# A change to a kernel

A Trainium2 kernel in raw Bass. Each change is traced through the code before it is run; then its result is given, and at the end why.

## The inputs

From the reference program:

~~~python
kernel_name = 'mk_perceiver_d2_seqx_r8_123c5b'
~~~

The reference program's inputs, by name, type and shape:

~~~text
x: float32 [64, 64, 128]
ctx_768: float32 [64, 128, 96]
mask_BxS2_bk0: bool [64, 128]
L0_xattn_ln_x_g: float32 [96]
L0_xattn_ln_x_b: float32 [96]
L0_xattn_ln_l_g: float32 [128]
L0_xattn_ln_l_b: float32 [128]
L0_xattn_qn_g: float32 [64]
L0_xattn_kn_g: float32 [64]
L0_xattn_Wq: float32 [128, 128]
L0_xattn_Wkv: float32 [256, 96]
L0_xattn_Wlkv: float32 [256, 128]
L0_xattn_Wo: float32 [128, 128]
L0_xattn_bo: float32 [128]
L0_attn_W_qkv: float32 [384, 128]
L0_ffn_ln_g: float32 [128]
L0_ffn_ln_b: float32 [128]
L0_ffn_bn_g: float32 [128]
L0_ffn_bn_b: float32 [128]
L0_ffn_bn_mean: float32 [128]
L0_ffn_bn_var: float32 [128]
L0_ffn_Wr: float32 [128, 8]
L0_ffn_br: float32 [8]
L0_ffn_W_down: float32 [8, 128, 64]
L0_ffn_b_down: float32 [8, 64]
L0_ffn_W_up: float32 [8, 64, 128]
L0_ffn_b_up: float32 [8, 128]
L1_xattn_Wq: float32 [128, 128]
L1_xattn_bq: float32 [128]
L1_xattn_Wk: float32 [96, 128]
L1_xattn_bk: float32 [128]
L1_xattn_Wv: float32 [96, 128]
L1_xattn_bv: float32 [128]
L1_xattn_Wo: float32 [128, 128]
L1_xattn_bo: float32 [128]
L1_attn_global_token: float32 [1, 1, 128]
L1_attn_qkv_w: float32 [384, 128]
L1_attn_proj_w: float32 [128, 128]
L1_attn_proj_b: float32 [128]
L1_ffn_router_w: float32 [8, 128]
L1_ffn_gate_w: float32 [8, 128, 256]
L1_ffn_gate_b: float32 [8, 256]
L1_ffn_up_w: float32 [8, 128, 256]
L1_ffn_up_b: float32 [8, 256]
L1_ffn_down_w: float32 [8, 256, 128]
L1_ffn_down_b: float32 [8, 128]
~~~

## The kernel

This version passes the check below. Parts that the changes do not touch are left out, as marked.

~~~python
from contextlib import ExitStack
import concourse.bass as bass
from concourse import mybir
ALU = mybir.AluOpType
ACT = mybir.ActivationFunctionType
F32 = mybir.dt.float32
BF16 = mybir.dt.bfloat16
U8 = mybir.dt.uint8
AX_X = mybir.AxisListType.X
P = 128
B, S, C = 64, 64, 128
TILES = B * S // P
M, CC = 128, 96
G = 4
GW = G * P
# ... lines 16 to 21 left out
HP, HD = 8, 8
SC0 = HD0 ** -0.5
SC1 = C ** -0.5
SC4 = 16 ** -0.5
SC5 = HD ** -0.5
E = 8
H0 = 64
CH0 = E * H0 // P
FC = 2
PAIR_TURNS = TILES // 2
GROUP_TURNS = GROUPS // 2
LNX_G, LNX_B, LNL_G, LNL_B, QN_G, KN_G, FLN_G, FLN_B, BN_G, BN_B, BN_M, BN_V, BQ4, BK4, GTOK = range(15)
# ... lines 34 to 41 stand in the diff
    with ExitStack() as stack:
        def sb(name, shape, dt=F32):
            return stack.enter_context(nc.sbuf_tensor(name, shape, dt))
        def sem(name):
            return stack.enter_context(nc.semaphore(name))
        def two(name):
            return [sem(f"{name}_{s}") for s in range(2)]
        bank = [[stack.enter_context(nc.psum_tensor(f"bank{s}{i}", [P, 512], F32)) for i in range(2)] for s in range(2)]
        wide = [stack.enter_context(nc.psum_tensor(f"wide{s}", [P, 2, 512], F32)) for s in range(2)]
        x_sb = sb("x_sb", [P, TILES * C])
        ctx_sb = sb("ctx_sb", [P, B * CC])
        feat_T = sb("feat_T", [P, TILES * P])
        stats = sb("stats", [P, TILES * 6])
        cstats = sb("cstats", [P, B * 6])
        mean = sb("mean", [P, TILES])
        rstd = sb("rstd", [P, TILES])
        cmean = sb("cmean", [P, B])
        crstd = sb("crstd", [P, B])
        st_a = sb("st_a", [P, B])
        st_b = sb("st_b", [P, B])
        st_c = sb("st_c", [P, B])
        st_d = sb("st_d", [P, B])
# ... lines 64 to 70 stand in the diff
        hm_sb = sb("hm_sb", [P, 2 * HP])
        sel2_sb = sb("sel2_sb", [2, P], BF16)
        qneg_sb = sb("qneg_sb", [1, P], BF16)
        e64_sb = sb("e64_sb", [1, 4 * (S + 1)], BF16)
        esel_sb = sb("esel_sb", [E, E * H0])
        mask_sb = sb("mask_sb", [2, TILES * M], U8)
        mneg = sb("mneg", [2, TILES * M], BF16)
# ... lines 78 to 85 left out
        wq4 = sb("wq4", [P, C])
        wk4 = sb("wk4", [CC, C])
        wv4 = sb("wv4", [CC, C])
        wo4 = sb("wo4", [P, 2, C])
        wqkv5 = sb("wqkv5", [P, 3 * C])
        wo5 = sb("wo5", [P, 2, C])
# ... lines 92 to 97 left out
        bq4s = sb("bq4s", [P, 1])
        def col(i):
            return cols_sb[:, i:i + 1]
        def pairs(name, shape, dt=F32):
            return [sb(f"{name}{s}", shape, dt) for s in range(2)]
        xn = pairs("xn", [P, G, C])
        xT = pairs("xT", [P, GW])
        xb = pairs("xb", [P, C])
        probs = pairs("probs", [P, HP, P])
        probsT = pairs("probsT", [P, HP, P])
        big = pairs("big", [P, 2, 2 * HP, S])
        sm = pairs("sm", [P, 64])
        sm2 = pairs("sm2", [P, 64])
        sm3 = pairs("sm3", [P, 64])
        loaded = sem("loaded")
        consts = sem("consts")
        vec = sem("vec")
        stat_var = sem("stat_var")
        stat_rstd = sem("stat_rstd")
        x_done = sem("x_done")
# ... lines 118 to 128 left out
        loaded_later = sem("loaded_later")
# ... lines 130 to 154 left out
        lg2 = sb("lg2", [B, E])
        ex = sb("ex", [B, E])
        pick = sb("pick", [B, E])
        coef = sb("coef", [B, E])
        coefT = sb("coefT", [E, B])
        cspr = sb("cspr", [P, CH0 * B])
        hr = [bigf[s].rearrange("p (c n) -> p c n", c=CH0) for s in range(2)]
        ctok = [flat[0][s][0:E, 0:GW] for s in range(2)]
        ctxT_s = pairs("ctxT_s", [CC, 2 * M])
        kT4 = pairs("kT4", [P, 2 * M])
# ... lines 165 to 170 stand in the diff
        route = [sb(f"route{i}", [P, TILES * E]) for i in range(5)]
        r_l0 = rl_all[:, :].rearrange("p (t e) -> p t e", e=E)
        r_1, r_2, r_3, r_e, r_l = [r[:, :].rearrange("p (t e) -> p t e", e=E) for r in route]
        r_3f = route[2]
        wst = sb("wst", [P, G * E])
        wTs = flat[1][0][0:E, 0:GW]
        sg = [flat[0][0][:, 0:512], flat[0][0][:, 512:1024]]
        hf = [flat[0][1][:, 0:512], flat[0][1][:, 512:1024]]
        yacc = xn[0]
        a_normed, a_turned, a_lnT, a_proj, a_sq = sem("a_normed"), sem("a_turned"), sem("a_lnT"), sem("a_proj"), sem("a_sq")
        a_ss, a_ssm, a_rk, a_qkn, a_qkT = sem("a_ss"), sem("a_ssm"), sem("a_rk"), sem("a_qkn"), sem("a_qkT")
        a_qTs, a_scores, a_nmx, a_exp = sem("a_qTs"), sem("a_scores"), sem("a_nmx"), sem("a_exp")
        a_rden, a_pn, a_pT, a_pTs = sem("a_rden"), sem("a_pn"), sem("a_pT"), sem("a_pTs")
        a_oT, a_oTs, a_y, a_xb, a_upd = sem("a_oT"), sem("a_oTs"), sem("a_y"), sem("a_xb"), sem("a_upd")
        b_normed, b_turned, b_xT, b_qk, b_v = sem("b_normed"), sem("b_turned"), sem("b_xT"), sem("b_qk"), sem("b_v")
        b_q, b_kv, b_scores, b_nmx, b_sub = sem("b_q"), sem("b_kv"), sem("b_scores"), sem("b_nmx"), sem("b_sub")
        b_exp, b_den, b_rden, b_pT, b_pTs, b_o, b_upd = (sem("b_exp"), sem("b_den"), sem("b_rden"), sem("b_pT"),
                                                         sem("b_pTs"), sem("b_o"), sem("b_upd"))
        b_zero = sem("b_zero")
        c_normed, c_turned, c_z = sem("c_normed"), sem("c_turned"), sem("c_z")
        c_zsum, c_route, c_logits, c_exp, c_coef = sem("c_zsum"), sem("c_route"), sem("c_logits"), sem("c_exp"), sem("c_coef")
        c_coefT, c_spread, c_spread_s = sem("c_coefT"), sem("c_spread"), sem("c_spread_s")
        c_tok, c_h, c_relu, c_hm, c_y, c_upd = sem("c_tok"), sem("c_h"), sem("c_relu"), sem("c_hm"), sem("c_y"), sem("c_upd")
        d_ctx, d_normed, d_turned, d_xT, d_proj, d_qk = (two("d_ctx"), sem("d_normed"), sem("d_turned"), sem("d_xT"),
                                                         sem("d_proj"), sem("d_qk"))
        d_v, d_qm, d_scores, d_nmx, d_sub, d_exp = (sem("d_v"), sem("d_qm"), sem("d_scores"), sem("d_nmx"),
# ... lines 197 to 203 stand in the diff
        f_wst, f_wT, f_wTs, f_yb, f_acc0 = sem("f_wst"), sem("f_wT"), sem("f_wTs"), sem("f_yb"), sem("f_acc0")
        f_gu, f_silu, f_h, f_down, f_acc, f_upd = (sem("f_gu"), sem("f_silu"), sem("f_h"), sem("f_down"), sem("f_acc"),
                                                   sem("f_upd"))
        stored = sem("stored")
        st = stats[:, :].rearrange("p (t k) -> p t k", k=6)
        cst = cstats[:, :].rearrange("p (t k) -> p t k", k=6)
        KX = S + 1
        def xt(tile, n=1):
# ... lines 212 to 217 stand in the diff
                sp.dma_start(dst, src).then_inc(loaded, 16)
            for dst, src in later:
                sp.dma_start(dst, src).then_inc(loaded_later, 16)
            for s in range(2):
# ... lines 222 to 228 stand in the diff
                sp.dma_start(out[:, bass.ds(g * G, G), :],
                             xt(g * G, G).rearrange("p (t c) -> p t c", c=C)).then_inc(stored, 16)
            sp.wait_ge(stored, 16 * GROUPS)
        @block.gpsimd
        def _(pool):
            nc.gpsimd.memset(neg_half[:, :], -0.5).then_inc(consts, 1)
            pool.wait_ge(consts, 1)
            def power(n, dst, width):
                pool.wait_ge(stat_var, n)
                nc.gpsimd.tensor_tensor(dst, st_v[:, 0:width], neg_half[:, 0:width], ALU.pow).then_inc(stat_rstd, 1)
# ... lines 239 to 241 left out
            with pool.Fori(0, PAIR_TURNS) as t:
                for s in range(2):
                    tile = 2 * t + s
                    pool.wait_ge(a_normed, 2 * t + s + 1)
                    nc.gpsimd.tensor_tensor(xb[s][:, :], xt(tile), rows_sb[:, BO0, :], ALU.add).then_inc(a_xb, 1)
# ... lines 247 to 257 left out
            with pool.Fori(0, GROUP_TURNS) as t:
                for s in range(2):
                    g = 2 * t + s
                    pool.wait_ge(c_h, 2 * CH0 * t + s + 1)
                    nc.gpsimd.tensor_copy(ctok[s].rearrange("p (b q) -> p b q", q=S),
                                          spread(coefT[:, bass.ds(g * 2 * G, 2 * G)], S)).then_inc(c_tok, 1)
            for k, bo, n in ((0, BO4, 5), (1, BO5, 6)):
                power(n, rstd[:, :], TILES)
                if k == 0:
# ... lines 267 to 284 stand in the diff
            ID, SQ, EXP = ACT.Identity, ACT.Square, ACT.Exp
            act.wait_ge(loaded, LOADED)
            act.wait_ge(loaded_later, LATER)
            act.wait_ge(vec, 2)
            with act.Fori(0, PAIR_TURNS) as t:
                for s in range(2):
                    T = bank[s][0]
                    act.wait_ge(a_turned, 2 * t + s + 1)
                    nc.scalar.activation(lnT[s], T[:, 0:P], ID, bias=col(LNL_B), scale=col(LNL_G))
                    nc.scalar.activation(cnT[s][0:CC, :], T[0:CC, P:3 * P], ID, bias=cols_sb[0:CC, LNX_B:LNX_B + 1],
                                         scale=cols_sb[0:CC, LNX_G:LNX_G + 1]).then_inc(a_lnT, 1)
# ... lines 296 to 301 left out
                for s in range(2):
                    act.wait_ge(a_qkT, 2 * t + s + 1)
                    nc.scalar.activation(qT0[s], bank[s][0][:, 0:P], ID, scale=gq0[:, 0:1])
                    nc.scalar.activation(kT0[s], bank[s][0][:, P:4 * P], ID).then_inc(a_qTs, 1)
                for s in range(2):
                    act.wait_ge(a_nmx, 2 * t + s + 1)
                    for h in range(2):
                        ins = nc.scalar.activation(p0[s][:, h, :], (bank[s][1], wide[s][:, 0, :])[h][:, 0:NK0], EXP,
                                                   bias=sm[s][:, 24 + h:25 + h], scale=1.0,
                                                   accum_out=sm[s][:, 26 + h:27 + h])
                    ins.then_inc(a_exp, 1)
                for s in range(2):
                    act.wait_ge(a_pT, 2 * t + s + 1)
                    nc.scalar.activation(pT0[s][:, 0:2 * P], bank[s][0][:, 0:2 * P], ID)
                    nc.scalar.activation(pT0[s][0:S, 2 * P:4 * P], bank[s][0][0:S, 2 * P:4 * P], ID).then_inc(a_pTs, 1)
                for s in range(2):
                    act.wait_ge(a_oT, 2 * t + s + 1)
                    nc.scalar.activation(oT0[s], wide[s][:, 0, 0:P], ID).then_inc(a_oTs, 1)
            act.wait_ge(b_zero, 2)
            with act.Fori(0, GROUP_TURNS) as t:
                for s in range(2):
                    act.wait_ge(b_turned, 2 * t + s + 1)
                    nc.scalar.activation(xT[s][:, :], bank[s][0][:, :], ID).then_inc(b_xT, 1)
                for s in range(2):
                    act.wait_ge(b_qk, 2 * t + s + 1)
                    nc.scalar.activation(bq[s], wide[s][:, 0, :], ID, scale=SC1).then_inc(b_q, 1)
                for s in range(2):
                    act.wait_ge(b_sub, 2 * t + s + 1)
                    for b in range(2):
                        half = slice(b * S, (b + 1) * S)
# ... lines 332 to 334 left out
                for s in range(2):
                    act.wait_ge(b_pT, 2 * t + s + 1)
                    nc.scalar.activation(bpT[s], wide[s][:, 1, :], ID).then_inc(b_pTs, 1)
            with act.Fori(0, GROUP_TURNS) as t:
                for s in range(2):
                    act.wait_ge(c_turned, 2 * t + s + 1)
                    nc.scalar.activation(feat_T[:, bass.ds((2 * t + s) * GW, GW)], bank[s][0][:, :], ID,
                                         bias=col(FLN_B), scale=col(FLN_G)).then_inc(c_z, 1)
            act.wait_ge(c_route, 2)
            nc.scalar.activation(ex[:, :], lg2[:, :], EXP, accum_out=rt64[:, 2:3]).then_inc(c_exp, 1)
            with act.Fori(0, GROUP_TURNS) as t:
                for c in range(CH0):
                    for s in range(2):
                        act.wait_ge(c_h, 2 * (CH0 * t + c) + s + 1)
                        nc.scalar.activation(hr[s][:, c, :], bank[s][c % 2][:, :], ACT.Relu,
# ... lines 350 to 391 stand in the diff
                    nc.scalar.activation(xT[s][:, :], bank[s][0][:, :], ID).then_inc(f_xT, 1)
                    nc.scalar.activation(feat_T[:, bass.ds((2 * t + s) * GW, GW)], bank[s][0][:, :],
                                         ID).then_inc(f_xT, 1)
            act.wait_ge(f_vec, 2)
            nc.scalar.activation(r_e, r_l, EXP).then_inc(f_exp, 1)
            with act.Fori(0, GROUPS) as g:
                act.wait_ge(f_wT, g + 1)
                nc.scalar.activation(wTs, wide[1][0:E, 0, :], ID).then_inc(f_wTs, 1)
                for k in range(E * FC):
                    act.wait_ge(f_gu, E * FC * g + k + 1)
                    nc.scalar.activation(sg[k % 2], bank[k % 2][0][:, :], ACT.Silu,
                                         bias=col(GATE_B + k)).then_inc(f_silu, 1)
        @block.vector
        def _(dve):
            SUB, MUL, ADD, MAX = ALU.subtract, ALU.mult, ALU.add, ALU.max
# ... lines 407 to 412 left out
            def variance(src, mean_dst, n, a, b):
# ... lines 414 to 421 left out
                v.tensor_scalar(st_v[:, 0:n], st_a[:, 0:n], a, b, MUL, ADD).then_inc(vec, 1)
                dve.wait_ge(vec, done[0])
                v.tensor_scalar(st_a[:, 0:1], st_v[:, 0:1], 1.0, None, MUL).then_inc(stat_var, 1)
            TWICE = (1.0 + EPS, EPS * EPS)
            ONCE = (1.0, EPS)
            def normalise(dst, tile, n, normed):
                for j in range(n):
                    ins = v.tensor_scalar(dst[:, j, :], xt(tile + j), mean[:, bass.ds(tile + j, 1)],
                                          rstd[:, bass.ds(tile + j, 1)], SUB, MUL)
                ins.then_inc(normed, 1)
# ... lines 432 to 435 left out
            v.scalar_tensor_tensor(gq0[:, :], col(QN_G), SC0, col(KN_G), MUL, MUL).then_inc(vec, 1)
            dve.wait_ge(vec, done[0])
            v.tensor_scalar(bq4s[:, :], col(BQ4), SC4, None, MUL).then_inc(d_bq, 1)
            for s in range(2):
                v.tensor_copy(xg[s][:, :, 0:1], spread(col(GTOK), 2).rearrange("p a b -> p b a")).then_inc(d_gtok, 1)
# ... lines 441 to 500 left out
            with dve.Fori(0, GROUP_TURNS) as t:
# ... lines 502 to 508 left out
                for s in range(2):
                    sc = bank[s][1][:, 0:G * S].rearrange("p (j k) -> p j k", k=S)
                    dve.wait_ge(b_scores, 2 * t + s + 1)
                    v.tensor_reduce(sm[s][:, 0:G], sc, AX_X, MAX).then_inc(b_nmx, 1)
                for s in range(2):
                    sc = bank[s][1][:, 0:G * S].rearrange("p (j k) -> p j k", k=S)
# ... lines 515 to 548 left out
            v.tensor_scalar(rt[:, 0:1], col(BN_V), EPS, None, ADD).then_inc(c_route, 1)
# ... lines 550 to 553 left out
            v.tensor_scalar(zbn[:, :], zsum[:, :], rt[:, 4:5], rt[:, 3:4], MUL, SUB).then_inc(c_zsum, 1)
# ... lines 555 to 557 left out
            v.tensor_scalar(lg2[:, :], lg[:, :], rt64[:, 0:1], None, SUB).then_inc(c_route, 1)
# ... lines 559 to 563 left out
            v.tensor_scalar(coef[:, :], pick[:, :], rt64[:, 1:2], rt64[:, 3:4], ALU.is_equal, MUL).then_inc(c_coef, 1)
            dve.wait_ge(c_coefT, 1)
            v.tensor_copy(coefT[:, :], bank[0][1][0:E, 0:B]).then_inc(c_coef, 1)
            dve.wait_ge(c_spread, 1)
            v.tensor_copy(cspr[:, :], bank[1][0][:, 0:CH0 * B]).then_inc(c_spread_s, 1)
            dve.wait_ge(c_spread_s, 1)
            with dve.Fori(0, GROUP_TURNS) as t:
                for c in range(CH0):
                    for s in range(2):
                        g = 2 * t + s
                        dve.wait_ge(c_relu, 2 * (CH0 * t + c) + s + 1)
                        v.tensor_tensor(hr[s][:, c, :].rearrange("p (b q) -> p b q", q=S),
                                        hr[s][:, c, :].rearrange("p (b q) -> p b q", q=S),
                                        spread(cspr[:, bass.ds(c * B + g * 2 * G, 2 * G)], S), MUL).then_inc(c_hm, 1)
                for s in range(2):
                    g = 2 * t + s
                    dve.wait_ge(c_y, 2 * t + s + 1)
                    v.tensor_tensor(xt(g * G, G), wide[s][:, 0, :], xt(g * G, G), ADD).then_inc(c_upd, 1)
                for s in range(2):
                    g = 2 * t + s
                    dve.wait_ge(c_upd, 2 * t + s + 1)
                    for j in range(G):
                        v.bn_stats(stats[:, bass.ds((g * G + j) * 6, 6)], xt(g * G + j))
            link(v.memset(st_a[:, 0:1], 0.0))
            variance(st, mean[:, :], TILES, *ONCE)
            dve.wait_ge(stat_rstd, 5)
# ... lines 590 to 643 stand in the diff
            with dve.Fori(0, GROUP_TURNS) as t:
                for s in range(2):
                    normalise(xn[s], (2 * t + s) * G, G, f_normed)
                for s in range(2):
                    dve.wait_ge(f_logits, 2 * t + s + 1)
                    v.tensor_scalar(rl_all[:, bass.ds((2 * t + s) * G * E, G * E)], bank[s][1][:, 0:G * E], 1.0, None, MUL).then_inc(f_logits_s, 1)
            dve.wait_ge(f_logits_s, GROUPS)
            def best(dst, kd, logits, m):
                link(v.tensor_reduce(m, logits, AX_X, MAX))
                link(v.tensor_tensor(dst, logits, spread(m, E), ALU.is_ge))
# ... lines 654 to 657 left out
            v.tensor_tensor(r_l, r_l0, spread(st_a[:, 0:TILES], E), SUB).then_inc(f_vec, 2)
# ... lines 659 to 670 left out
            with dve.Fori(0, GROUPS) as g:
# ... lines 672 to 679 left out
                for k in range(E * FC):
                    if k == 2:
                        dve.wait_ge(f_yb, g + 1)
                        v.tensor_tensor(yacc[:, :, :].rearrange("p j c -> p (j c)"), wide[1][:, 1, :], xt(g * G, G),
                                        ADD).then_inc(f_acc, 1)
                    dve.wait_ge(f_silu, E * FC * g + k + 1)
                    v.scalar_tensor_tensor(hf[k % 2], bank[k % 2][1][:, :], col(UP_B + k), sg[k % 2], ADD,
                                           MUL).then_inc(f_h, 1)
# ... lines 688 to 694 left out
        def _(pe):
            mm, ident_ap = nc.tensor.matmul, id_sb[:, :]
# ... lines 697 to 705 left out
            with pe.Fori(0, PAIR_TURNS) as t:
# ... lines 707 to 727 left out
                for s in range(2):
                    sc = [bank[s][1], wide[s][:, 0, :]]
# ... lines 730 to 797 left out
            mm(bank[0][0][0:B, 0:E], zbn[:, :], wr2[:, :], start=True, stop=True).then_inc(c_logits, 1)
            pe.wait_ge(c_coef, 1)
            nc.tensor.transpose(bank[0][1][0:E, 0:B], coef[:, :], id_sb[0:B, 0:B]).then_inc(c_coefT, 1)
# ... lines 801 to 805 left out
            with pe.Fori(0, GROUP_TURNS) as t:
                for c in range(CH0):
                    for s in range(2):
                        if c >= 2:
                            pe.wait_ge(c_relu, 2 * (CH0 * t + c - 2) + s + 1)
                        mm(bank[s][c % 2][:, :], wdown2[:, c * P:(c + 1) * P], feat_T[:, bass.ds((2 * t + s) * GW, GW)],
                           start=True, stop=True).then_inc(c_h, 1)
                for s in range(2):
                    pe.wait_ge(c_hm, 2 * (CH0 * t + CH0 - 1) + s + 1)
                    pe.wait_ge(c_tok, 2 * t + s + 1)
                    for j in range(G):
                        y = wide[s][:, 0, j * C:(j + 1) * C]
                        for c in range(CH0):
                            mm(y, hr[s][:, c, j * P:(j + 1) * P], wup2[:, c, :], start=(c == 0), stop=False)
# ... lines 820 to 886 stand in the diff
                    pe.wait_ge(f_xT, 4 * t + 2 * s + 2)
                    for j in range(G):
                        ins = mm(bank[s][1][:, j * E:(j + 1) * E], xT[s][:, j * P:(j + 1) * P], wr6[:, :], start=True, stop=True)
                    ins.then_inc(f_logits, 1)
            pe.wait_ge(f_logits_s, GROUPS)
            with pe.Fori(0, GROUPS) as g:
                xg_T = feat_T[:, bass.ds(g * GW, GW)]
                def gate_up(k):
                    mm(bank[k % 2][0][:, :], wgate6[:, k, :], xg_T, start=True, stop=True)
                    mm(bank[k % 2][1][:, :], wup6[:, k, :], xg_T, start=True, stop=True).then_inc(f_gu, 1)
                def down(k):
                    e, f = k // FC, k % FC
                    pe.wait_ge(f_h, E * FC * g + k + 1)
# ... lines 900 to 920 left out
def kernel(**inputs):
# ... lines 922 to 924 left out
    i = {k: np.asarray(a) for k, a in inputs.items()}
    f32 = np.float32
    bf16 = mybir.dt.np(mybir.dt.bfloat16)
    def column(a):
        c = np.zeros((P, 1), f32)
        c[:a.shape[0], 0] = a
        return c
    vectors = [column(i["L0_xattn_" + n]) for n in ("ln_x_g", "ln_x_b", "ln_l_g", "ln_l_b")]
    vectors += [column(np.tile(i["L0_xattn_" + n], 2)) for n in ("qn_g", "kn_g")]
    vectors += [column(i["L0_ffn_" + n]) for n in ("ln_g", "ln_b", "bn_g", "bn_b", "bn_mean", "bn_var")]
# ... lines 935 to 941 stand in the diff
    part = np.arange(P)
    sel2 = (part[None, :] // S == np.arange(2)[:, None]).astype(bf16)
    qneg = np.where(part % S == S - 1, 0.0, NEG).astype(bf16)[None, :]
    e64 = np.tile(np.arange(S + 1) == S, 4).astype(bf16)[None, :]
    arrays = {
        "x": i["x"].reshape(TILES, P, C).transpose(1, 0, 2),
        "ctx": i["ctx_768"].transpose(1, 0, 2),
# ... lines 949 to 955 stand in the diff
        "headmask": (part[:, None] // HD == np.arange(2 * HP)[None, :]).astype(f32),
        "sel2": sel2, "qneg": qneg, "e64": e64,
        "esel": (np.arange(E * H0)[None, :] // H0 == np.arange(E)[:, None]).astype(f32),
        "w_kv0": i["L0_xattn_Wkv"].T,
        "w_qkv0": np.concatenate([i["L0_xattn_Wq"].T, i["L0_xattn_Wlkv"].T], axis=1),
        "w_o0": i["L0_xattn_Wo"].T,
        "w_qkv1": i["L0_attn_W_qkv"].T,
        "w_r2": i["L0_ffn_Wr"],
        "w_down2": i["L0_ffn_W_down"].transpose(1, 0, 2).reshape(C, E * H0),
# ... lines 965 to 982 left out
~~~

## The check

Each version is built for the chip and then run in the instruction-level simulator with its race detector on. The run must end, and the outputs must be finite and agree with the reference within bounds. A version can fail by a data race, a semaphore race, a deadlock, NaN or inf, wrong values, a read of memory that it has not written, or a refusal by the build. The simulator fills memory that was never written with NaN and refuses most reads of bytes that still belong to an earlier tile.

## Change 1, to the kernel above

~~~diff
--- before.py
+++ after.py
@@ -34,8 +34,9 @@
 BDOWN = 15
 GATE_B = BDOWN + CH0
 UP_B = GATE_B + E * FC
-NCOLS = UP_B + E * FC
-BO0, BV4, BO4, BO5 = range(4)
+BV4H = UP_B + E * FC
+NCOLS = BV4H + 2
+BO0, BO4, BO5 = range(3)
 def perceiver_kernel(nc, x, ctx, ctxT, mask, cols, rows, br, iota8, ident, headmask, sel2, qneg, e64, esel,
                      w_kv0, w_qkv0, w_o0, w_qkv1, w_r2, w_down2, w_up2, b_up2,
                      w_q4, w_k4, w_v4, w_o4, w_qkv5, w_o5, w_r6, w_gate6, w_up6, w_down6, b_down6, out):
@@ -64,7 +65,7 @@
         st_v = sb("st_v", [P, B])
         neg_half = sb("neg_half", [P, B])
         cols_sb = sb("cols_sb", [P, NCOLS])
-        rows_sb = sb("rows_sb", [P, 4, C])
+        rows_sb = sb("rows_sb", [P, 3, C])
         br_sb = sb("br_sb", [B, E])
         iota_sb = sb("iota_sb", [P, E])
         id_sb = sb("id_sb", [P, P])
@@ -165,6 +166,10 @@
         vaug = pairs("vaug", [P, 2, HP, 17])
         on4 = pairs("on4", [P, P])
         oT4 = pairs("oT4", [P, 2, P])
+        ysb = pairs("ysb", [P, C])
+        S_ps = wide
+        T_ps = bank[0]
+        A_ps, O_ps = bank[1]
         mst = pairs("mst", [2, M], BF16)
         xg = pairs("xg", [P, 2, S + 1])
         rl_all = sb("rl_all", [P, TILES * E])
@@ -197,7 +202,7 @@
                                                     sem("d_sub"), sem("d_exp"))
         d_pT, d_pTs, d_o, d_rden, d_on, d_oT, d_oTs = (sem("d_pT"), sem("d_pTs"), sem("d_o"), sem("d_rden"),
                                                        sem("d_on"), sem("d_oT"), sem("d_oTs"))
-        d_y, d_xb, d_upd = sem("d_y"), sem("d_xb"), sem("d_upd")
+        d_y, d_xb, d_upd, d_ys, d_vp = sem("d_y"), sem("d_xb"), sem("d_upd"), sem("d_ys"), sem("d_vp")
         d_ones, d_gtok, d_bq = sem("d_ones"), sem("d_gtok"), sem("d_bq")
         f_normed, f_turned, f_xT, f_logits = sem("f_normed"), sem("f_turned"), sem("f_xT"), sem("f_logits")
         f_logits_s, f_vec, f_exp, f_w = sem("f_logits_s"), sem("f_vec"), sem("f_exp"), sem("f_w")
@@ -212,6 +217,19 @@
             return x_sb[:, bass.ds(tile * C, n * C)]
         def spread(ap, n):
             return ap.unsqueeze(len(ap.shape)).to_broadcast(list(ap.shape) + [n])
+        def live(c):
+            return 0 <= c < B
+        def live_tile(i):
+            return 0 <= i < TILES
+        def run_slots(eng, k, slot):
+            first = k * (B // 4)
+            for c in range(-3, 6):
+                slot(first, c)
+            with eng.Fori(first, first + 13) as t:
+                for c in range(6, 10):
+                    slot(t, c)
+            for c in range(6 + 13 * 4, B + 6):
+                slot(first, c)
         @block.sync
         def _(sp):
             for dst, src in loads:
@@ -222,7 +240,7 @@
                 sp.dma_start(ctxT_s[s][:, :], ctxT[:, s * 2 * M:(s + 1) * 2 * M]).then_inc(d_ctx[s], 16)
             with sp.Fori(1, PAIR_TURNS) as t:
                 for s in range(2):
-                    sp.wait_ge(d_proj, 2 * t + s - 1)
+                    sp.wait_ge(d_vp, 2 * t + s - 1)
                     sp.dma_start(ctxT_s[s][:, :], ctxT[:, bass.ds((2 * t + s) * 2 * M, 2 * M)]).then_inc(d_ctx[s], 16)
             with sp.Fori(0, GROUPS) as g:
                 sp.wait_ge(f_upd, g + 1)
@@ -267,18 +285,27 @@
                     for s in range(2):
                         nc.gpsimd.memset(vaug[s][:, :, :, 16:17], 1.0).then_inc(d_ones, 1)
                         nc.gpsimd.memset(on4[s][:, HP * HD:P], 0.0).then_inc(d_ones, 1)
-                with pool.Fori(k * PAIR_TURNS, (k + 1) * PAIR_TURNS) as t:
-                    for s in range(2):
-                        tile = 2 * (t - k * PAIR_TURNS) + s
-                        pool.wait_ge(d_normed, 2 * t + s + 1)
-                        nc.gpsimd.tensor_tensor(xb[s][:, :], xt(tile), rows_sb[:, bo, :], ALU.add).then_inc(d_xb, 1)
-                    for b in range(2):
-                        for s in range(2):
-                            pool.wait_ge(d_qk, 4 * t + 2 * s + 1)
-                            nc.gpsimd.tensor_tensor(
-                                big[s][:, b, :, :],
-                                xT[s][:, 256 + b * S:256 + (b + 1) * S].unsqueeze(1).to_broadcast([P, 2 * HP, S]),
-                                spread(hm_sb[:, :], S), ALU.mult).then_inc(d_qm, 1)
+                def pool_slot(t, c):
+                    u, b, here = 4 * t + c, c % 2, 2 * t + c // 2
+                    par = (c // 2 + 1) % 2
+                    if b == 0 and live(c - 6):
+                        pool.wait_ge(d_ys, 2 * t + (c - 6) // 2 + 1)
+                        pool.wait_ge(d_xb, 2 * t + (c - 6) // 2 + 1)
+                        tile = 2 * t + (c - 6) // 2 - k * TILES
+                        nc.gpsimd.tensor_tensor(xt(tile), xt(tile), ysb[(c - 6) // 2 % 2][:, :], ALU.add).then_inc(d_upd, 1)
+                    if live_tile(c // 2 + 1):
+                        pool.wait_ge(d_qk, 2 * here + 3)
+                        if live(c - 2):
+                            pool.wait_ge(d_scores, u - 1)
+                        nc.gpsimd.tensor_tensor(
+                            big[par][:, b, :, :],
+                            xT[par][:, 256 + b * S:256 + (b + 1) * S].unsqueeze(1).to_broadcast([P, 2 * HP, S]),
+                            spread(hm_sb[:, :], S), ALU.mult).then_inc(d_qm, 1)
+                    if b == 1 and live_tile(c // 2 + 2):
+                        pool.wait_ge(d_normed, here + 3)
+                        tile = here + 2 - k * TILES
+                        nc.gpsimd.tensor_tensor(xt(tile), xt(tile), rows_sb[:, bo, :], ALU.add).then_inc(d_xb, 1)
+                run_slots(pool, k, pool_slot)
             power(7, rstd[:, :], TILES)
         @block.scalar
         def _(act):
@@ -350,42 +377,55 @@
                                              bias=col(BDOWN + c)).then_inc(c_relu, 1)
             act.wait_ge(d_bq, 1)
             act.wait_ge(d_gtok, 2)
+            act.wait_ge(d_ones, 4)
             for k in range(2):
                 keys = (M, KX)[k]
-                with act.Fori(k * PAIR_TURNS, (k + 1) * PAIR_TURNS) as t:
-                    for s in range(2):
-                        act.wait_ge(d_turned, 2 * t + s + 1)
+                def act_slot(t, c):
+                    u, b, here = 4 * t + c, c % 2, 2 * t + c // 2
+                    par = (c // 2 + 1) % 2
+                    if live(c - 1):
+                        act.wait_ge(d_sub, u)
+                        nc.scalar.activation(probs[1 - b][:, :, 0:keys], probs[1 - b][:, :, 0:keys], EXP).then_inc(d_exp, 1)
+                    if b == 0 and live_tile(c // 2 + 1):
+                        act.wait_ge(d_turned, here + 2)
                         if k == 0:
-                            nc.scalar.activation(xT[s][:, 0:P], bank[s][0][:, 0:P], ID).then_inc(d_xT, 1)
+                            nc.scalar.activation(xT[par][:, 0:P], A_ps[:, 0:P], ID).then_inc(d_xT, 1)
                         else:
-                            nc.scalar.activation(xg[s][:, :, 1:KX],
-                                                 bank[s][0][:, 0:P].rearrange("p (b q) -> p b q", b=2),
+                            nc.scalar.activation(xg[par][:, :, 1:KX], A_ps[:, 0:P].rearrange("p (b q) -> p b q", b=2),
                                                  ID).then_inc(d_xT, 1)
-                    for s in range(2):
-                        act.wait_ge(d_proj, 2 * t + s + 1)
+                        act.wait_ge(d_proj, here + 2)
+                        qT, kT = xT[par][:, 256:384], kT4[par][:, 0:2 * keys]
                         if k == 0:
-                            nc.scalar.activation(xT[s][:, 256:384], bank[s][1][:, 0:P], ID, bias=bq4s[:, 0:1],
-                                                 scale=SC4).then_inc(d_qk, 1)
-                            nc.scalar.activation(kT4[s][:, 0:2 * keys], bank[s][1][:, P:P + 2 * keys], ID,
-                                                 bias=col(BK4)).then_inc(d_qk, 1)
+                            nc.scalar.activation(qT, A_ps[:, 0:P], ID, bias=bq4s[:, 0:1], scale=SC4).then_inc(d_qk, 1)
+                            nc.scalar.activation(kT, A_ps[:, P:P + 2 * keys], ID, bias=col(BK4)).then_inc(d_qk, 1)
                         else:
-                            nc.scalar.activation(xT[s][:, 256:384], bank[s][1][:, 0:P], ID, scale=SC5).then_inc(d_qk, 1)
-                            nc.scalar.activation(kT4[s][:, 0:2 * keys], bank[s][1][:, P:P + 2 * keys],
-                                                 ID).then_inc(d_qk, 1)
-                    for b in range(2):
-                        for s in range(2):
-                            act.wait_ge(d_sub, 4 * t + 2 * b + s + 1)
-                            nc.scalar.activation(probs[s][:, :, 0:keys], probs[s][:, :, 0:keys], EXP).then_inc(d_exp, 1)
-                        for s in range(2):
-                            for half in range(2):
-                                act.wait_ge(d_pT, 8 * t + 4 * b + 2 * s + half + 1)
-                                nc.scalar.activation(
-                                    probsT[s][0:keys, 4 * half:4 * half + 4, :],
-                                    bank[s][half][0:keys, :].rearrange("p (h q) -> p h q", q=P),
-                                    ID).then_inc(d_pTs, 1)
-                        for s in range(2):
-                            act.wait_ge(d_oT, 4 * t + 2 * b + s + 1)
-                            nc.scalar.activation(oT4[s][:, b, :], bank[s][0][:, 0:P], ID).then_inc(d_oTs, 1)
+                            nc.scalar.activation(qT, A_ps[:, 0:P], ID, scale=SC5).then_inc(d_qk, 1)
+                            nc.scalar.activation(kT, A_ps[:, P:P + 2 * keys], ID).then_inc(d_qk, 1)
+                    if b == 1 and live(c - 5):
+                        act.wait_ge(d_y, (c - 5) // 2 + 2 * t + 1)
+                        nc.scalar.activation(ysb[(c - 5) // 2 % 2][:, :], A_ps[:, 256:256 + C], ID).then_inc(d_ys, 1)
+                    if b == 1 and live_tile(c // 2 + 1):
+                        act.wait_ge(d_vp, here + 2)
+                        nc.scalar.activation(vaug[par][0:keys, :, :, 0:16],
+                                             A_ps[0:keys, 0:2 * P].rearrange("p (b h d) -> p b h d", b=2, d=16),
+                                             ID).then_inc(d_v, 1)
+                    if live(c - 1):
+                        for half in range(2):
+                            act.wait_ge(d_pT, 2 * u - 1 + half)
+                            nc.scalar.activation(probsT[1 - b][0:keys, 4 * half:4 * half + 4, :],
+                                                 T_ps[half][0:keys, :].rearrange("p (h q) -> p h q", q=P),
+                                                 ID).then_inc(d_pTs, 1)
+                    if live(c - 3):
+                        act.wait_ge(d_oT, u - 2)
+                        dst = oT4[(c - 3) // 2 % 2]
+                        if k == 0:
+                            for h in range(2):
+                                ins = nc.scalar.activation(dst[:, 1 - b, h * S:(h + 1) * S], A_ps[:, 384 + h * S:384 + (h + 1) * S],
+                                                           ID, bias=col(BV4H + h))
+                        else:
+                            ins = nc.scalar.activation(dst[:, 1 - b, :], A_ps[:, 384:512], ID)
+                        ins.then_inc(d_oTs, 1)
+                run_slots(act, k, act_slot)
             with act.Fori(0, GROUP_TURNS) as t:
                 for s in range(2):
                     act.wait_ge(f_turned, 2 * t + s + 1)
@@ -590,54 +630,37 @@
             dve.wait_ge(d_ones, 4)
             for k in range(2):
                 keys = (M, KX)[k]
-                with dve.Fori(k * PAIR_TURNS, (k + 1) * PAIR_TURNS) as t:
-                    for s in range(2):
-                        normalise(xn[s], 2 * (t - k * PAIR_TURNS) + s, 1, d_normed)
-                    for s in range(2):
-                        dve.wait_ge(d_proj, 2 * t + s + 1)
-                        for b in range(2):
-                            dst = vaug[s][0:keys, b, :, 0:16]
-                            src = bank[s][0][0:keys, b * P:(b + 1) * P].rearrange("p (h d) -> p h d", d=16)
-                            if k == 0:
-                                ins = v.tensor_tensor(dst, src, rows_sb[0:keys, BV4, :].rearrange("p (h d) -> p h d", d=16), ADD)
-                            else:
-                                ins = v.tensor_copy(dst, src)
-                        ins.then_inc(d_v, 1)
-                    for b in range(2):
-                        def sc(s):
-                            return wide[s][:, :, 0:4 * keys].rearrange("p c (h k) -> p c h k", h=4)
-                        for s in range(2):
-                            dve.wait_ge(d_scores, 4 * t + 2 * b + s + 1)
-                            v.tensor_reduce(sm[s][:, 0:HP].rearrange("p (c h) -> p c h", c=2), sc(s), AX_X,
-                                            MAX).then_inc(d_nmx, 1)
-                        for s in range(2):
-                            dve.wait_ge(d_nmx, 4 * t + 2 * b + s + 1)
-                            for c in range(2):
-                                ins = v.tensor_tensor(probs[s][:, 4 * c:4 * c + 4, 0:keys], sc(s)[:, c, :, :],
-                                                      spread(sm[s][:, 4 * c:4 * c + 4], keys), SUB)
-                            ins.then_inc(d_sub, 1)
-                        def ov(s):
-                            return wide[s][:, 0, 0:HP * 17].rearrange("p (h d) -> p h d", d=17)
-                        for s in range(2):
-                            dve.wait_ge(d_o, 4 * t + 2 * b + s + 1)
-                            v.reciprocal(sm[s][:, 16:16 + HP], ov(s)[:, :, 16]).then_inc(d_rden, 1)
-                        for s in range(2):
-                            dve.wait_ge(d_rden, 4 * t + 2 * b + s + 1)
-                            for h in range(2):
-                                half = slice(h * S, (h + 1) * S)
-                                ins = v.tensor_tensor(on4[s][half, 0:HP * HD].rearrange("p (h d) -> p h d", d=HD),
-                                                      ov(s)[half, :, h * HD:(h + 1) * HD],
-                                                      spread(sm[s][half, 16:16 + HP], HD), MUL)
-                            ins.then_inc(d_on, 1)
-                    for s in range(2):
-                        tile = 2 * (t - k * PAIR_TURNS) + s
-                        dve.wait_ge(d_y, 2 * t + s + 1)
-                        dve.wait_ge(d_xb, 2 * t + s + 1)
-                        v.tensor_tensor(xt(tile), bank[s][1][:, 0:C], xb[s][:, :], ADD).then_inc(d_upd, 1)
-                    for s in range(2):
-                        tile = 2 * (t - k * PAIR_TURNS) + s
-                        dve.wait_ge(d_upd, 2 * t + s + 1)
+                def dve_slot(t, c):
+                    u, b, here = 4 * t + c, c % 2, 2 * t + c // 2
+                    sc = S_ps[b][:, :, 0:4 * keys].rearrange("p c (h k) -> p c h k", h=4)
+                    if live(c):
+                        dve.wait_ge(d_scores, u + 1)
+                        v.tensor_reduce(sm[b][:, 0:HP].rearrange("p (c h) -> p c h", c=2), sc, AX_X, MAX).then_inc(d_nmx, 1)
+                        dve.wait_ge(d_nmx, u + 1)
+                        for h in range(2):
+                            ins = v.tensor_tensor(probs[b][:, 4 * h:4 * h + 4, 0:keys], sc[:, h, :, :],
+                                                  spread(sm[b][:, 4 * h:4 * h + 4], keys), SUB)
+                        ins.then_inc(d_sub, 1)
+                    if b == 1 and live_tile(c // 2 + 2):
+                        if c // 2 + 2 >= 1:
+                            dve.wait_ge(d_turned, here + 2)
+                        normalise(xn[0], here + 2 - k * TILES, 1, d_normed)
+                    if live(c - 2):
+                        ov = O_ps[:, 0:HP * 17].rearrange("p (h d) -> p h d", d=17)
+                        dve.wait_ge(d_o, u - 1)
+                        v.reciprocal(sm[b][:, 16:16 + HP], ov[:, :, 16]).then_inc(d_rden, 1)
+                        dve.wait_ge(d_rden, u - 1)
+                        for h in range(2):
+                            half = slice(h * S, (h + 1) * S)
+                            ins = v.tensor_tensor(on4[b][half, 0:HP * HD].rearrange("p (h d) -> p h d", d=HD),
+                                                  ov[half, :, h * HD:(h + 1) * HD],
+                                                  spread(sm[b][half, 16:16 + HP], HD), MUL)
+                        ins.then_inc(d_on, 1)
+                    if b == 1 and live_tile((c - 7) // 2):
+                        dve.wait_ge(d_upd, 2 * t + (c - 7) // 2 + 1)
+                        tile = 2 * t + (c - 7) // 2 - k * TILES
                         v.bn_stats(stats[:, bass.ds(tile * 6, 6)], xt(tile))
+                run_slots(dve, k, dve_slot)
                 link(v.memset(st_a[:, 0:1], 0.0))
                 variance(st, mean[:, :], TILES, *ONCE)
                 dve.wait_ge(stat_rstd, 6 + k)
@@ -820,67 +843,92 @@
                         ins = mm(y, ctok[s][:, j * P:(j + 1) * P], bup2[:, :], start=False, stop=True)
                     ins.then_inc(c_y, 1)
             for k in range(2):
-                keys = (M, KX)[k]
-                wo = (wo4, wo5)[k]
-                with pe.Fori(k * PAIR_TURNS, (k + 1) * PAIR_TURNS) as t:
-                    for s in range(2):
-                        pe.wait_ge(d_normed, 2 * t + s + 1)
-                        nc.tensor.transpose(bank[s][0][:, 0:P], xn[s][:, 0, :], ident_ap).then_inc(d_turned, 1)
-                    for s in range(2):
-                        if k == 0:
-                            pe.wait_ge(d_ctx[s], 16 * t + 16)
-                            mm(bank[s][1][:, P:P + 2 * keys], wk4[:, :], ctxT_s[s][:, :], start=True, stop=True)
-                            pe.wait_ge(d_xT, 2 * t + s + 1)
-                            mm(bank[s][1][:, 0:P], wq4[:, :], xT[s][:, 0:P], start=True, stop=True)
-                            for b in range(2):
-                                ins = mm(bank[s][0][:, b * P:(b + 1) * P], ctxT_s[s][:, b * M:(b + 1) * M], wv4[:, :],
-                                         start=True, stop=True)
-                        else:
-                            pe.wait_ge(d_xT, 2 * t + s + 1)
-                            mm(bank[s][1][:, 0:P], wqkv5[:, 0:P], xg[s][:, :, 1:KX], start=True, stop=True)
-                            mm(bank[s][1][:, P:P + 2 * keys], wqkv5[:, P:2 * P], xg[s][:, :, :], start=True, stop=True)
-                            for b in range(2):
-                                ins = mm(bank[s][0][0:keys, b * P:(b + 1) * P], xg[s][:, b, :], wqkv5[:, 2 * P:3 * P],
-                                         start=True, stop=True)
-                        ins.then_inc(d_proj, 1)
-                    for b in range(2):
-                        for s in range(2):
-                            pe.wait_ge(d_qm, 4 * t + 2 * b + s + 1)
-                            pe.wait_ge(d_qk, 4 * t + 2 * s + 2)
-                            if k == 1:
-                                for c in range(2):
-                                    mm(wide[s][:, c, 0:4 * keys], qneg_sb[:, :], e64_sb[:, :], start=True, stop=False,
-                                       skip_group_check=True)
-                            for h in range(HP):
-                                ins = mm(wide[s][:, h // 4, h % 4 * keys:(h % 4 + 1) * keys],
-                                         big[s][:, b, 2 * h:2 * h + 2, :], kT4[s][:, b * keys:(b + 1) * keys],
-                                         start=(k == 0), stop=True, skip_group_check=(k == 1))
-                            ins.then_inc(d_scores, 1)
-                        for s in range(2):
-                            pe.wait_ge(d_exp, 4 * t + 2 * b + s + 1)
-                            if b == 0:
-                                pe.wait_ge(d_v, 2 * t + s + 1)
-                            for h in range(HP):
-                                ins = nc.tensor.transpose(bank[s][h // 4][0:keys, h % 4 * P:(h % 4 + 1) * P],
-                                                          probs[s][:, h, 0:keys], ident_ap)
-                                if h % 4 == 3:
-                                    ins.then_inc(d_pT, 1)
-                        for s in range(2):
-                            pe.wait_ge(d_pTs, 8 * t + 4 * b + 2 * s + 2)
-                            for h in range(HP):
-                                ins = mm(wide[s][:, 0, h * 17:(h + 1) * 17], probsT[s][0:keys, h, :],
-                                         vaug[s][0:keys, b, h, :], start=True, stop=True)
-                            ins.then_inc(d_o, 1)
-                        for s in range(2):
-                            pe.wait_ge(d_on, 4 * t + 2 * b + s + 1)
-                            nc.tensor.transpose(bank[s][0][:, 0:P], on4[s][:, :], ident_ap).then_inc(d_oT, 1)
-                    for s in range(2):
-                        pe.wait_ge(d_oTs, 4 * t + 2 + s + 1)
-                        for b in range(2):
+                keys, wo = (M, KX)[k], (wo4, wo5)[k]
+                def pe_slot(t, c):
+                    u, b, here = 4 * t + c, c % 2, 2 * t + c // 2
+                    if live(c):
+                        pe.wait_ge(d_qm, u + 1)
+                        pe.wait_ge(d_qk, 2 * here + 2)
+                        if live(c - 2):
+                            pe.wait_ge(d_sub, u - 1)
+                        if k == 1:
                             for h in range(2):
-                                ins = mm(bank[s][1][b * S:(b + 1) * S, 0:C], oT4[s][:, b, h * S:(h + 1) * S], wo[:, h, :],
+                                mm(S_ps[b][:, h, 0:4 * keys], qneg_sb[:, :], e64_sb[:, :], start=True, stop=False,
+                                   skip_group_check=True)
+                        for h in range(HP):
+                            ins = mm(S_ps[b][:, h // 4, h % 4 * keys:(h % 4 + 1) * keys],
+                                     big[c // 2 % 2][:, b, 2 * h:2 * h + 2, :],
+                                     kT4[c // 2 % 2][:, b * keys:(b + 1) * keys],
+                                     start=(k == 0), stop=True, skip_group_check=(k == 1))
+                        ins.then_inc(d_scores, 1)
+                    if b == 0 and live_tile(c // 2 + 1):
+                        pe.wait_ge(d_normed, here + 2)
+                        if live(c - 4):
+                            pe.wait_ge(d_oTs, u - 3)
+                        elif live_tile(c // 2):
+                            pe.wait_ge(d_v, here + 1)
+                        nc.tensor.transpose(A_ps[:, 0:P], xn[0][:, 0, :], ident_ap).then_inc(d_turned, 1)
+                    if b == 1 and live(c - 5):
+                        pe.wait_ge(d_oTs, u - 3)
+                        for n in range(2):
+                            for h in range(2):
+                                ins = mm(A_ps[n * S:(n + 1) * S, 256:256 + C],
+                                         oT4[(c - 5) // 2 % 2][:, n, h * S:(h + 1) * S], wo[:, h, :],
                                          start=(h == 0), stop=(h == 1))
                         ins.then_inc(d_y, 1)
+                    if live(c - 2):
+                        pe.wait_ge(d_pTs, 2 * u - 2)
+                        pe.wait_ge(d_v, here)
+                        if live(c - 3):
+                            pe.wait_ge(d_on, u - 2)
+                        for h in range(HP):
+                            ins = mm(O_ps[:, h * 17:(h + 1) * 17], probsT[b][0:keys, h, :],
+                                     vaug[(c - 2) // 2 % 2][0:keys, b, h, :], start=True, stop=True)
+                        ins.then_inc(d_o, 1)
+                    if b == 0 and live_tile(c // 2 + 1):
+                        par = (c // 2 + 1) % 2
+                        if k == 0:
+                            pe.wait_ge(d_ctx[par], 16 * (t + (c // 2 + 1) // 2 + 1))
+                        pe.wait_ge(d_xT, here + 2)
+                        if k == 0:
+                            mm(A_ps[:, P:P + 2 * keys], wk4[:, :], ctxT_s[par][:, :], start=True, stop=True)
+                            ins = mm(A_ps[:, 0:P], wq4[:, :], xT[par][:, 0:P], start=True, stop=True)
+                        else:
+                            mm(A_ps[:, 0:P], wqkv5[:, 0:P], xg[par][:, :, 1:KX], start=True, stop=True)
+                            ins = mm(A_ps[:, P:P + 2 * keys], wqkv5[:, P:2 * P], xg[par][:, :, :], start=True, stop=True)
+                        ins.then_inc(d_proj, 1)
+                    if b == 1 and live_tile(c // 2 + 1):
+                        par = (c // 2 + 1) % 2
+                        pe.wait_ge(d_qk, 2 * here + 4)
+                        if live(c - 5):
+                            pe.wait_ge(d_ys, (c - 5) // 2 + 2 * t + 1)
+                        elif live(c - 4):
+                            pe.wait_ge(d_oTs, u - 3)
+                        for n in range(2):
+                            lhs = ctxT_s[par][:, n * M:(n + 1) * M] if k == 0 else xg[par][:, n, :]
+                            ins = mm(A_ps[0:keys, n * P:(n + 1) * P], lhs, wv4[:, :] if k == 0 else wqkv5[:, 2 * P:3 * P],
+                                     start=True, stop=True)
+                        ins.then_inc(d_vp, 1)
+                    if live(c - 1):
+                        pe.wait_ge(d_exp, u)
+                        for h in range(HP):
+                            ins = nc.tensor.transpose(T_ps[h // 4][0:keys, h % 4 * P:(h % 4 + 1) * P],
+                                                      probs[1 - b][:, h, 0:keys], ident_ap)
+                            if h % 4 == 3:
+                                ins.then_inc(d_pT, 1)
+                    if live(c - 3):
+                        pe.wait_ge(d_on, u - 2)
+                        if live_tile(c // 2 + 1):
+                            if b == 0:
+                                pe.wait_ge(d_qk, 2 * here + 4)
+                            else:
+                                pe.wait_ge(d_v, here + 2)
+                        elif live(c - 5):
+                            pe.wait_ge(d_ys, (c - 5) // 2 + 2 * t + 1)
+                        if live(c - 4):
+                            pe.wait_ge(d_oTs, u - 3)
+                        nc.tensor.transpose(A_ps[:, 384:512], on4[1 - b][:, :], ident_ap).then_inc(d_oT, 1)
+                run_slots(pe, k, pe_slot)
             with pe.Fori(0, GROUP_TURNS) as t:
                 turn_groups(t, f_normed, f_turned, [bank[0][0], bank[1][0]])
                 for s in range(2):
@@ -935,7 +983,8 @@
     vectors += [column(i["L1_xattn_bq"]), column(i["L1_xattn_bk"]), column(i["L1_attn_global_token"].reshape(C))]
     vectors += [i["L0_ffn_b_down"].reshape(CH0, P).T, i["L1_ffn_gate_b"].reshape(E * FC, P).T,
                 i["L1_ffn_up_b"].reshape(E * FC, P).T]
-    row_vectors = np.stack([i["L0_xattn_bo"], i["L1_xattn_bv"], i["L1_xattn_bo"], i["L1_attn_proj_b"]])
+    vectors += [column(i["L1_xattn_bv"].reshape(HP, 2, HD)[:, h].reshape(HP * HD)) for h in range(2)]
+    row_vectors = np.stack([i["L0_xattn_bo"], i["L1_xattn_bo"], i["L1_attn_proj_b"]])
     def heads(w):
         w = w.reshape(HP, 2, HD, C).transpose(0, 2, 1, 3).reshape(HP * HD, 2, C)
         return np.concatenate([w, np.zeros_like(w)])
@@ -949,7 +998,7 @@
         "ctxT": i["ctx_768"].transpose(2, 0, 1).reshape(CC, B * M),
         "mask": i["mask_BxS2_bk0"].reshape(TILES, 2, M).transpose(1, 0, 2).reshape(2, TILES * M),
         "cols": np.concatenate(vectors, axis=1),
-        "rows": np.broadcast_to(row_vectors[None], (P, 4, C)),
+        "rows": np.broadcast_to(row_vectors[None], (P, 3, C)),
         "br": np.broadcast_to(i["L0_ffn_br"][None], (B, E)),
         "iota8": np.broadcast_to(np.arange(E, 0, -1).astype(f32)[None], (P, E)),
         "ident": np.eye(P, dtype=f32),
~~~

### Trace

1. Hunks in order.
- Constants: `BV4H` adds two columns to `cols_sb`; `rows_sb` drops to 3 rows.
- Buffers: `ysb` is a pair of [P, C]. `S_ps = wide`, `T_ps = bank[0]`, `A_ps, O_ps = bank[1]`.
- Semaphores: `d_ys` and `d_vp` are new.
- Helpers: `live`, `live_tile`, `run_slots`.
- Sync: the ctxT reload now waits `d_vp`.
- Pool: the `xt += ysb` update, masked q into `big`, and `xt += bo` in place.
- ACT: exp, copies of xT/q/k, `ysb`, `vaug`, `probsT`, and `oT4` with the bv bias.
- DVE: max, sub, normalise into `xn[0]`, reciprocal, on4, bn_stats.
- PE: scores, turn, y, O, projections, V, probs turns, oT turn.
- Host: split bv columns, rows of 3.

2. Trip ranges. TILES = 32, B = 64, PAIR_TURNS = 16, so first = 16k. Slots run c = -3..5, then t = first..first+12 with c = 6..9 (effective slots 6..57), then 58..69. Every slot from -3 to 69 appears once. For k = 1, u = 64 + c, and block semaphores have risen by 64 in k = 0. Parities use c//2 plus the even 2t, so they hold in the loop.

3. Normalise and transpose. At DVE slot -3 tile 0 is normalised (`d_normed` 1). PE slot -2 waits here+2 = 1. At slot -1 DVE waits `d_turned` 1 before overwriting `xn[0]` with tile 1. Pool adds bo after `d_normed` here+3, which is 1 at slot -3. For k = 1 the tile is 30+2-32 = 0. The numbers match.

4. Does the shared bank `A_ps` collide between PE writes and ACT reads? PE's turn in even slot c waits `d_oTs` u-3, the last ACT read of slot c-1. Slots 0 and 2 wait `d_v` here+1 instead. Projection waits `d_xT`; the even oT turn waits `d_qk` 2*here+4. In odd slots y waits `d_oTs` u-3, V waits `d_ys` plus `d_qk`, and the oT turn waits `d_v` here+2. At slot 3 neither branch of V applies, but no oT has yet been written and `d_qk` covers the q/k reads. In slots 62 and 63 the `elif live(c - 5)` arm waits `d_ys` 29 and 30, and the `if live(c - 4)` behind it waits `d_oTs` 59 and 60. Every printed pair is ordered both ways. The columns V 0:256, y 256:384 and oT 384:512 have no open group crossing: y's h = 0, 1 pair is issued without interruption.

5. The other banks. `S_ps[b]` is rewritten after `d_sub` u-1. `T_ps` is rewritten after the same slot's `d_pTs` 2u-2. `O_ps` waits `d_on` u-2. DVE alone reads S and O, and ACT alone reads T.

6. SBUF pairs. `probs[b]`: DVE's write for block c waits `d_scores` u+1, issued after PE's slot c-1 turns of block c-2. `probsT`: ACT waits `d_pT` of slot c, after the O matmul of c-3. `on4[b]`: DVE waits `d_o` u-1, after PE's oT turn of c-4. `vaug[par]`: `d_vp` of slot c follows the O matmul of block c-2. `big[par][b]`: block c+2 waits `d_scores` u-1, block c-2. `kT4`, `xT`, `xg`: ACT's writes follow `d_turned` of slot c, after the scores of c-1. `oT4`: tile m+2 is first written at slot 2m+7, while y of tile m ran at 2m+5. PE order closes that one, since TensorE matmuls complete in program order by the Trainium skill's TensorE matmul and clock gate page.

7. ctxT: the first reload, t = 1, s = 0, waits `d_vp` 1, and the k matmul of tile 0 is earlier on PE. `d_ctx[par]` demands 16 for tiles 0 and 1, then 32. It fits.

8. Values. Softmax weights sum to one, so bv may be added after normalising; `reshape(HP, 2, HD)[:, h]` matches the 64 rows of `on4` for half h. The upper 64 rows are zero in both `on4` and `wo`. The residual becomes xt + bo + y, with the `d_xb` wait between Pool's two in-place adds. `act.wait_ge(d_ones, 4)` precedes the `vaug` writes.

9. Deadlock? Slot c of each engine waits only on the same or earlier slots. Pool's even-slot update waits `d_ys` from ACT slot c-1. DVE's odd bn_stats waits `d_upd` from Pool slot c-1, and the normalise that Pool's odd slot needs precedes it. No cycle shows.

10. `ysb` has two slots. The writer is `ysb[(c - 5) // 2 % 2]` on ACT at odd c, after `act.wait_ge(d_y, ...)`. The reader is Pool at even c for tile (c-6)//2. Reader after writer is closed by `d_ys`. Is the overwrite of tile n held until Pool has read tile n-2? ACT never waits `d_upd`, so an indirect chain has to do it.

11. Middle trip, c = 21, n = 8: Pool reads tile 6 at slot 18. Pool slot 19 then raises `d_qm` for block 21. PE slot 21 waits `d_qm` u+1 before its scores, then issues y, and ACT waits that `d_y`. Each Q7 core works in order, so the chain closes. It also closes for c = 63, n = 29: Pool read tile 27 at slot 60, and block 63's `d_qm` comes at slot 61.

12. Tail, c = 65, n = 30, buffer `ysb[0]`. Pool reads tile 28 at slot 62. There `live_tile(c // 2 + 1)` is live_tile(32), false, so no `d_qm` follows. The last one was at slot 61, before this read. PE slot 65 has no scores. Its y waits `d_oTs` 62, for block 61. That comes from the oT turn in PE slot 64, which waits `d_on` 62, `d_ys` 30 and `d_oTs` 61.

13. Might DVE carry `d_upd`? bn_stats of tile 28 waits `d_upd` 29 in DVE slot 63, but stands after both `d_sub` 64 and `d_on` 62 of that slot. Those two are all that PE and ACT need up to y of tile 30. `d_on` 63, the first signal behind bn_stats, is waited in PE slot 65 after y. ACT's own waits up to there are `d_sub` 64, `d_pT`, `d_oT` 62 and `d_y` 31. None includes Pool's read of tile 28. The same holds for n = 31 against tile 29: Pool slot 64, DVE bn_stats at slot 65 after `d_on` 64, ACT write at slot 67.

14. So ACT's write of `ysb[0]` for tile 30 is unordered with Pool's read for tile 28. In usual timing Pool reads sooner, so values would probably survive, but no semaphore orders the pair. The tail of k = 1 repeats it.

15. Weighing: banks, counts, values and progress close. The one fault is the write-after-read on `ysb` in the drain slots, met at the end of k = 0 whatever the timing, as a missing order. The forecast is a data race; the residual doubt is whether the detector judges by ordering or by actual overlap.

Verdict before the run: it fails with a data race (chance of passing: 17 in 100).

### Result

The version failed with a data race.

~~~text
RaceCondition: Single-core race (core 0)
WRITE(ysb0) without proper synchronization with prior op READ(ysb0) which is Pool instruction #215, but this WRITE is only synchronized with Pool instructions through #214.
Prior Instruction I-368 :  PL TensorTensor wait:S[d_xb]>=29 out=[dt.float32@x_sb_set+3584:[[4096, 128], [1, 128]]] in=[dt.float32@x_sb_set+3584:[[4096, 128], [1, 128]], dt.float32@ysb0_set:[[128, 128], [1, 128]]] op=AluOpType.add  update:S[d_upd]++1
Current Instruction I-964 : ACT Activation wait:S[d_y]>=31 out=[dt.float32@ysb0_set:[[128, 128], [1, 128]]] in=[dt.float32@bank10_set+256:[[512, 128], [1, 128]], 0, 1, 0] func=ActivationFunctionType.Identity  update:S[d_ys]++1
~~~

## Trying a fix

Step 12 found this fault. The message's ACT write of ysb0, I-964 with `d_y` 31, is tile 30; Pool's read I-368 at offset 3584 = 28 * 128 is tile 28, with `d_xb` 29. ACT is synchronized only through #214, one short of #215. ACT needs `d_upd` 29 there.

~~~diff
--- before.py
+++ after.py
@@ -403,4 +403,6 @@
                             nc.scalar.activation(kT, A_ps[:, P:P + 2 * keys], ID).then_inc(d_qk, 1)
                     if b == 1 and live(c - 5):
+                        if live(c - 9):
+                            act.wait_ge(d_upd, (c - 5) // 2 + 2 * t - 1)
                         act.wait_ge(d_y, (c - 5) // 2 + 2 * t + 1)
                         nc.scalar.activation(ysb[(c - 5) // 2 % 2][:, :], A_ps[:, 256:256 + C], ID).then_inc(d_ys, 1)
~~~

Writing tile n now waits for `d_upd` n - 1, Pool's read of tile n - 2; this gives 29 and 30 at slots 65 and 67, and 32 more for k = 1. Slots at c = 7 of the loop keep the chain through `d_qm`. Pool's update lies three slots earlier and needs only `d_ys` from ACT slot c - 4, so no cycle appears. What remains is a fault hidden behind this one, in the k = 1 half or in values. Chance of passing: 86 in 100.

The patched version passed the check.

In this build the simulator's race detector found no further race; the patched version was not run on a chip. The patch cures the fault and keeps the whole change. At c = 9 in the loop, and at slots 59, 61 and 63, its wait repeats order that `d_qm` already carries. "needs only `d_ys` from ACT slot c - 4" is false: the same update also has `pool.wait_ge(d_xb, ...)`, and Pool's earlier waits precede it.

## Why change 1 failed

The rule that engines are ordered only by semaphores comes from the Trainium skill's architecture page. Before the change there was no `ysb`: DVE added the projection straight from `bank[s][1]`, after `d_y` and `d_xb`. A chip could be harmed too: if Pool runs late, tile 28 would add tile 30's projection (not run).

The trace in hindsight. Steps 12 and 13 decided it: the `d_qm` chain ends before Pool's read, and `d_upd` is waited too late in DVE to help. One detail of step 13 is false: the first signal behind that `bn_stats` is `d_rden` 63, which only DVE waits for; `d_on` 63 is the first that another engine waits for, so the conclusion stands. Step 8 misnames the layout: the 64 values that the bias matches are columns 0:64 of `on4`, and its zeros are columns 64:128; they become rows only after the turn into `oT4`. Step 14's view that Pool usually reads sooner is a guess about timing, not run. The result settles step 15's doubt: the detector judges by ordering. The second pair, tile 31 against tile 29, and the k = 1 tail are not named by the message; in the patched version the same wait covers both.

To carry over. When a software pipeline adds a two-slot buffer between two engines, check the overwrite against the read two tiles earlier in the drain slots too, where a `live` or `live_tile` guard may have stopped the semaphore that carried the order indirectly.
